# A change to a kernel

A Trainium2 kernel in raw Bass. Each change is traced through the code before it is run; then its result is given, and at the end why.

## The inputs

From the reference program:

~~~python
kernel_name = 'mk_lm_tower_d4_tok_ids256_r4_b9722d'
~~~

The reference program's inputs, by name, type and shape:

~~~text
x: int32 [4, 512]
mask_BSS_b0_1: bool [4, 512, 512]
fside_BSS_rel_dist: float32 [4, 512, 512]
L0_tok_atom_embed: float32 [100, 64]
L0_tok_neighbor_embed: float32 [100, 64]
L0_tok_w_rd: float32 [64]
L0_tok_w1: float32 [128, 64]
L0_tok_b1: float32 [64]
L0_tok_gamma: float32 [64]
L0_tok_beta: float32 [64]
L0_tok_w2: float32 [64, 64]
L0_tok_b2: float32 [64]
L0_attn_Wks: float32 [8, 64, 32]
L0_attn_Wqs: float32 [8, 64, 32]
L0_attn_Wvs: float32 [8, 64, 64]
L0_attn_Wo: float32 [8, 64, 64]
L0_ffn_gate_w: float32 [64, 16]
L0_ffn_gate_b: float32 [16]
L0_ffn_w1: float32 [16, 64, 128]
L0_ffn_b1: float32 [16, 128]
L0_ffn_w2: float32 [16, 128, 64]
L0_ffn_b2: float32 [16, 64]
L0_ffn_gamma: float32 [64]
L0_ffn_beta: float32 [64]
L1_attn_Wq: float32 [64, 64]
L1_attn_Wk: float32 [64, 64]
L1_attn_Wv: float32 [64, 64]
L1_ffn_W_gat: float32 [64, 16]
L1_ffn_att_src: float32 [4, 4]
L1_ffn_att_dst: float32 [4, 4]
L1_ffn_b_gat: float32 [16]
L1_ffn_ln_gamma: float32 [16]
L1_ffn_ln_beta: float32 [16]
L1_ffn_W1: float32 [4, 64, 128]
L1_ffn_b1: float32 [4, 128]
L1_ffn_W2: float32 [4, 128, 64]
L1_ffn_b2: float32 [4, 64]
L1_ffn_edge_index: int32 [2, 262144]
L2_attn_W_qkv: float32 [192, 64]
L2_attn_b_qkv: float32 [192]
L2_attn_kln_w: float32 [16, 1, 4]
L2_attn_kln_b: float32 [16, 1, 4]
L2_attn_vln_w: float32 [16, 1, 4]
L2_attn_vln_b: float32 [16, 1, 4]
L2_attn_W_proj: float32 [64, 64]
L2_attn_b_proj: float32 [64]
L2_ffn_router_w: float32 [8, 64]
L2_ffn_w1: float32 [8, 64, 64]
L2_ffn_b1: float32 [8, 64]
L2_ffn_w2: float32 [8, 64, 64]
L2_ffn_b2: float32 [8, 64]
L3_attn_Q: float32 [8, 32, 64]
L3_attn_K: float32 [8, 32, 64]
L3_attn_VO: float32 [8, 64, 64]
L3_ffn_ln1_w: float32 [64]
L3_ffn_ln2_w: float32 [64]
L3_ffn_wq: float32 [64, 64]
L3_ffn_wk: float32 [32, 64]
L3_ffn_wv: float32 [32, 64]
L3_ffn_wo: float32 [64, 64]
L3_ffn_router_w: float32 [8, 64]
L3_ffn_w1: float32 [8, 170, 64]
L3_ffn_w2: float32 [8, 64, 170]
L3_ffn_w3: float32 [8, 170, 64]
~~~

## The kernel

This version passes the check below. Parts that the changes do not touch are left out, as marked.

~~~python
from contextlib import ExitStack, contextmanager, nullcontext
import numpy as np
import concourse.bass as bass
from concourse import mybir
F32 = mybir.dt.float32
BF16 = mybir.dt.bfloat16
I32 = mybir.dt.int32
F8 = mybir.dt.float8e5
U8 = mybir.dt.uint8
U32 = mybir.dt.uint32
ALU = mybir.AluOpType
ACT = mybir.ActivationFunctionType
AX = mybir.AxisListType
P = 128
B, S, D = 4, 512, 64
NT = B * S // P
# ... lines 17 to 25 left out
        self.sem = ctx.enter_context(nc.semaphore(name))
        self.count = 0
class Tally:
    def __init__(self, signal, start, per=0, i=0):
        self.s, self.start, self.per, self.i, self.k = signal, start, per, i, 0
    def up(self):
        self.k += 1
        return self.s.sem
    def at(self, k):
        return self.i * self.per + (self.start + k) if self.per else self.start + k
# ... lines 36 to 42 left out
    at = {}
    a = 0
    for n, w in CONSTS.items():
        at[n] = out[:, a:a + w]
# ... lines 47 to 76 left out
def _program(nc, T, out, ctx):
# ... lines 78 to 81 left out
    vector_done = Signal(ctx, nc, "vector_done")
# ... lines 83 to 85 left out
    PS = ctx.enter_context(nc.psum_tensor("PS", [P, 8, 512], F32))
    PSh = PS[:].rearrange("p b n -> p (b n)").bitcast(BF16).rearrange("p (b n) -> p b n", b=8)
    @contextmanager
    def stage(pe=0, act=0, dve=0, pool=0, trips=1):
        per = lambda n: n if trips > 1 else 0
        marks = [(tensor_done, pe), (scalar_done, act), (vector_done, dve), (pool_done, pool)]
        with nc.Block() as block:
            made = []
            def tally(signal, n, i=0):
                t = Tally(signal, signal.count, per(n), i)
                made.append((t, n))
                return t
            def tallies(i=0):
                return [tally(s, n, i) for s, n in marks]
            yield block, tallies
        for s, n in marks:
            assert any(t.k for t, _ in made if t.s is s) == bool(n), s.sem
            for t, _ in made:
                assert t.s is not s or t.k in (0, n), (s.sem.name, t.k, n)
            s.count += n * trips
    H = sb("H", [P, NT, D])
    X = sb("X", [P, NT, D])
# ... lines 108 to 113 left out
    C, a = {}, 0
    for n, w in CONSTS.items():
        C[n] = Cc[:, a:a + w]
        a += w
    W = {}
# ... lines 119 to 123 left out
    for group, a, end in ((last_weights, 0, KEYS), (late_weights, KEYS, KEYS + EDGE)):
        for n in group:
            rows, cols = T["w_" + n].shape
# ... lines 127 to 134 left out
    ident = C["ident"]
# ... lines 136 to 138 left out
        with stage(pe=NT, act=4) as (block, tallies):
            @block.tensor
            def _(eng):
                pe, _, _, _ = tallies()
                for t in range(NT):
                    cols = slice((t % 4) * P, (t % 4 + 1) * P)
                    if width == 2 * D:
                        nc.tensor.matmul(PS[0:D, t // 4, cols], src[:, t, :], ident, start=True, stop=True)
                        nc.tensor.matmul(PS[D:2 * D, t // 4, cols], src[:, t, :], ident, start=True, stop=True, skip_group_check=True).then_inc(pe.up(), 1)
                    else:
                        nc.tensor.transpose(PS[0:width, t // 4, cols], src[:, t, :], ident).then_inc(pe.up(), 1)
            @block.scalar
            def _(eng):
                pe, act, _, _ = tallies()
                for c in range(4):
                    eng.wait_ge(tensor_done.sem, pe.at(4 * c + 4))
                    nc.scalar.copy(dst[:, c * 512:(c + 1) * 512], PS[0:width, c, :]).then_inc(act.up(), 1)
    def normalised(src, dst, eps=LN_EPS, center=True, gamma=None, beta=None, turned=None, act_fn=None, eps_out=None):
        n = 5 + 3 * center + (gamma is not None) + (beta is not None)
        with stage(act=1 + (act_fn is not None), dve=n - 0) as (block, tallies):
# ... lines 159 to 182 left out
            def _(eng):
                _, act, dve, _ = tallies()
                eng.wait_ge(vector_done.sem, dve.at(3 + 3 * center))
                nc.scalar.activation(st[:, 3, :], st[:, 2, :], ACT.Sqrt).then_inc(act.up(), 1)
                if act_fn is not None:
                    eng.wait_ge(vector_done.sem, dve.at(n))
                    nc.scalar.activation(dst[:], dst[:], act_fn).then_inc(act.up(), 1)
# ... lines 190 to 194 left out
        with stage(pe=NT, dve=nb) as (block, tallies):
            @block.tensor
            def _(eng):
                pe, _, _, _ = tallies()
                for t in range(NT):
                    o = PS[:, t // per_bank, (t % per_bank) * width:(t % per_bank + 1) * width]
                    for j, (s, w) in enumerate(srcs):
                        ins = nc.tensor.matmul(o, s[:, t * P:(t + 1) * P], w(t) if callable(w) else w, start=(j == 0), stop=(j == len(srcs) - 1))
                    ins.then_inc(pe.up(), 1)
            @block.vector
            def _(eng):
                pe, _, dve, _ = tallies()
                for c in range(nb):
                    tiles = slice(c * per_bank, (c + 1) * per_bank)
                    eng.wait_ge(tensor_done.sem, pe.at((c + 1) * per_bank))
                    p = PS[:, c, 0:per_bank * width].rearrange("p (t n) -> p t n", n=width)
                    if add is not None:
                        nc.vector.tensor_tensor(dst[:, tiles, :], p, add[:, tiles, :], ALU.add).then_inc(dve.up(), 1)
                    elif bias is not None:
                        nc.vector.tensor_tensor(dst[:, tiles, :], p, bc(bias, 1, per_bank), ALU.add).then_inc(dve.up(), 1)
                    else:
                        nc.vector.tensor_copy(dst[:, tiles, :], p).then_inc(dve.up(), 1)
    def summed(dst, x, y):
        with stage(dve=1) as (block, tallies):
            @block.vector
            def _(eng):
                _, _, dve, _ = tallies()
                nc.vector.tensor_tensor(dst[:], x[:], y[:], ALU.add).then_inc(dve.up(), 1)
    arena = sb("arena", [P, 16384])
    def part(at, shape, dt=F32, rows=P):
# ... lines 225 to 232 left out
    identh = sb("identh", [P, P], BF16)
# ... lines 234 to 269 left out
    def softmax_attention(nh, G, batch, project, vo_src, vo_of, values, dst, scale, ones=1.0, causal=False, rope=None):
        hr = P // nh
        NPAIR = nh // 2
        NV = vo_src.shape[-1] // D
        steps = [(g, c) for g in range(G) for c in range(TB)]
# ... lines 275 to 295 left out
        bank = lambda u: 2 * (number[u] % 3)
        base = {x: x.count for x in (vo_turned, vo_ready, xo_ready, proj_done, roped, qk_ready, rows_done, max_done, split_done, max_turned, max_ready, cols_done,
                                     exp_done, later_zeroed, mixed, ctx_ready, heads_out, norm_step, heads_normed, heads_added, last_added)}
        at = lambda signal, k: base[signal] + k + 1
# ... lines 300 to 314 left out
        with nc.Block() as block:
            @block.tensor
            def _(eng):
# ... lines 318 to 330 left out
                def rows(s):
# ... lines 332 to 389 left out
                turns = [n for n in range(NV)]
# ... lines 391 to 589 left out
    def linear_attention(G, batch, project, vo_src, vo_of, values, dst, eps):
# ... lines 591 to 608 left out
        bank = lambda u: 2 * (number[u] % 3)
        base = {x: x.count for x in (vo_turned, vo_ready, xo_ready, proj_done, elu_part, qk_ready, diag_done, masked, turned, keys_ready, state_done, state_ready,
                                     mixed, ctx_ready, heads_out, norm_step, heads_normed, heads_added, last_added)}
        at = lambda signal, k: base[signal] + k + 1
# ... lines 613 to 615 left out
        NV = vo_src.shape[-1] // D
# ... lines 617 to 627 left out
            def _(eng):
                for n in LATE:
                    eng.dma_start(W[n][:], held(n)).then_inc(late_in.sem, 16)
# ... lines 631 to 796 left out
            def _(eng):
                nc.gpsimd.tensor_copy(XO[:], values[:]).then_inc(xo_ready.sem, 1)
                eng.wait_ge(xo_ready.sem, at(xo_ready, 0))
                nc.gpsimd.memset(XO[:, :, D - 1:D], 1.0).then_inc(xo_ready.sem, 1)
                for n in range(2 * G - 2):
                    eng.wait_ge(heads_normed.sem, at(heads_normed, n))
                    for j in range(2):
                        b = batch(n // 2, j)
                        if 2 * n + j >= 1:
                            eng.wait_ge(heads_added.sem, at(heads_added, 2 * n + j - 1))
                        y = dst[:, b * TB:(b + 1) * TB, :]
                        nc.gpsimd.tensor_tensor(y, y, ON[:, n % 2, j, :].rearrange("p (c d) -> p c d", d=D), ALU.add).then_inc(heads_added.sem, 1)
                eng.wait_ge(heads_added.sem, at(heads_added, 4 * G - 5))
# ... lines 810 to 814 left out
        with stage(pe=1, act=1) as (block, tallies):
            @block.tensor
            def _(eng):
                pe, _, _, _ = tallies()
                for n, (l, r) in enumerate(pairs):
                    ins = nc.tensor.matmul(PS[0:D, 0, n * D:(n + 1) * D], l, r, start=True, stop=True)
                ins.then_inc(pe.up(), 1)
            @block.scalar
            def _(eng):
                pe, act, _, _ = tallies()
                eng.wait_ge(tensor_done.sem, pe.at(1))
                nc.scalar.copy(dst[:, 0:len(pairs) * D], PS[0:D, 0, 0:len(pairs) * D]).then_inc(act.up(), 1)
# ... lines 827 to 851 left out
    def experts(E, T, rows, w1, w2, act_fn, gate, base, dst, b1=None, w3=None, b2=None, store=False, aside=None, block=None, entered=None, between=None):
# ... lines 853 to 864 left out
        with nullcontext(block) as block:
            if aside is not None:
                @block.gpsimd
                def _(eng):
                    eng.wait_ge(gates_copied.sem, entered["quarter_copied"] + 2)
                    eng.wait_ge(gates_cast.sem, entered["quarter_copied"] + 2)
                    aside(eng)
            if store:
                @block.sync
                def _(eng):
                    for b in range(B):
                        eng.wait_ge(out_added.sem, a0 + b + 1)
                        eng.dma_start(out[b].rearrange("(t p) d -> p t d", p=P), dst[:, b * TB:(b + 1) * TB, :]).then_inc(written.sem, 16)
                    eng.wait_ge(written.sem, 16 * B)
            @block.tensor
            def _(eng):
                def up(n):
                    b, i = tiles[n]
                    if n >= RU:
                        eng.wait_ge(hidden_done.sem, h0 + n - RU + 1)
                    if w3 and n >= 2:
                        eng.wait_ge(mixed_done.sem, m0 + n - 1)
                    r = half(i)
                    ins = nc.tensor.matmul(PS[0:rows, up_bank(n), :], w1(i)[r], XT2[r, b * S:(b + 1) * S], start=True, stop=True)
                    if w3:
                        ins = nc.tensor.matmul(PS[0:rows, w3_bank(n), :], w3(i)[r], XT2[r, b * S:(b + 1) * S], start=True, stop=True)
                    ins.then_inc(up_done.sem, 1)
# ... lines 892 to 1039 left out
    def features(w, srcs_T, dst, scale=None, bias=None):
        rows = dst.shape[0]
        with stage(pe=4, act=4) as (block, tallies):
            @block.tensor
            def _(eng):
                pe, _, _, _ = tallies()
                for c in range(4):
                    terms = w(c) if callable(w) else [(w, srcs_T[:, c * S:(c + 1) * S])]
                    for j, (l, r) in enumerate(terms):
                        ins = nc.tensor.matmul(PS[0:rows, c, :], l, r, start=(j == 0), stop=(j == len(terms) - 1))
                    ins.then_inc(pe.up(), 1)
            @block.scalar
            def _(eng):
                pe, act, _, _ = tallies()
                for c in range(4):
                    eng.wait_ge(tensor_done.sem, pe.at(c + 1))
                    nc.scalar.activation(dst[:, c * S:(c + 1) * S], PS[0:rows, c, :], ACT.Identity,
                                         bias=0.0 if bias is None else bias, scale=1.0 if scale is None else scale).then_inc(act.up(), 1)
# ... lines 1058 to 1064 left out
    Y = sb("Y", [P, NT, D])
# ... lines 1066 to 1070 left out
    row = lambda n: W["r_" + n][:]
    NF = XT
    EPP = EDGES // P
    LOWS, HIGHS = 64, 32
# ... lines 1075 to 1099 left out
    peak = sb("peak", [P, 8])
    hits = sb("hits", [P, NT])
# ... lines 1102 to 1104 left out
    bins = sb("bins", [P, LOWS])
# ... lines 1106 to 1146 left out
    def opening():
        with nc.Block() as block:
            @block.sync
            def _(eng):
                eng.dma_start(edge_src, T["edges"][0]).then_inc(edges_in.sem, 16)
                eng.dma_start(edge_dst, T["edges"][1]).then_inc(edges_in.sem, 16)
                eng.dma_start(Cc[:], T["consts"]).then_inc(first_in.sem, 16)
                eng.wait_ge(edges_in.sem, 32)
                eng.dma_start(ADJ4, T["adj"]).then_inc(mask_in.sem, 16)
                for b in range(B):
                    eng.dma_start(by_batch(REL, b), by_batch(T["rel"], b)).then_inc(rel_in[b].sem, 16)
                for n in REST:
                    eng.dma_start(W[n][:], held(n)).then_inc(rest_in.sem, 16)
                eng.wait_ge(rest_in.sem, 16 * len(REST))
            @block.gpsimd
            def _(eng):
                v = nc.gpsimd
                eng.wait_ge(first_in.sem, 16 * (2 + len(FIRST)))
                v.tensor_copy(identh[:], ident).then_inc(made.sem, 1)
                v.tensor_scalar(notident[:], ident, -1.0, 1.0, ALU.mult, ALU.add).then_inc(made.sem, 1)
                v.tensor_copy(pickh[:], C["pick"]).then_inc(made.sem, 1)
                v.tensor_copy(causalh[:], C["causal"]).then_inc(made.sem, 1)
# ... lines 1169 to 1184 left out
            def _(eng):
# ... lines 1186 to 1203 left out
                def mask(b):
# ... lines 1205 to 1212 left out
                def joined(c):
                    tiles = slice(c * 8, (c + 1) * 8)
                    eng.wait_ge(joint_done.sem, c + 1)
                    v.tensor_tensor(Y[:, tiles, :], PS[:, 4 + c, :].rearrange("p (t n) -> p t n", n=D), bc(row("tok_b1"), 1, 8), ALU.add).then_inc(joint_out.sem, 1)
                def tokens(c):
                    tiles = slice(c * 8, (c + 1) * 8)
                    eng.wait_ge(token_done.sem, c + 1)
                    v.tensor_tensor(H[:, tiles, :], PS[:, 4 + c, :].rearrange("p (t n) -> p t n", n=D), bc(row("tok_b2"), 1, 8), ALU.add).then_inc(token_out.sem, 1)
# ... lines 1221 to 1226 left out
                v.tensor_scalar(OH[:], ids[:], C["col"][0:ATOMS], None, ALU.is_equal).then_inc(ids_hot.sem, 1)
# ... lines 1228 to 1248 left out
                v.reduce_sum(st[:, 0, :], Y[:], axis=AX.X).then_inc(spread_out.sem, 1)
# ... lines 1250 to 1253 left out
                v.tensor_tensor(tA[:], Y[:], bc(st[:, 1, :], 2, D), ALU.subtract).then_inc(spread_out.sem, 1)
# ... lines 1255 to 1258 left out
                v.reduce_sum(st[:, 2, :], tB[:], axis=AX.X).then_inc(spread_out.sem, 1)
# ... lines 1260 to 1267 left out
                v.tensor_tensor(X[:], X[:], bc(row("tok_gamma"), 1, NT), ALU.mult).then_inc(spread_out.sem, 1)
                eng.wait_ge(spread_out.sem, 9)
                v.tensor_tensor(X[:], X[:], bc(row("tok_beta"), 1, NT), ALU.add).then_inc(spread_out.sem, 1)
# ... lines 1271 to 1354 left out
            def _(eng):
# ... lines 1356 to 1358 left out
                for c in range(4):
                    eng.wait_ge(embedded.sem, c + 1)
                    nc.scalar.copy(ET[:, c * S:(c + 1) * S], PS[0:D, c, :]).then_inc(embed_out.sem, 1)
                for c in range(2):
                    eng.wait_ge(near_done.sem, c + 1)
                    nc.scalar.copy(NB[:, c * 8:(c + 1) * 8, :], PS[:, 4 + c, :].rearrange("p (t n) -> p t n", n=D)).then_inc(near_out.sem, 1)
                eng.wait_ge(keyed.sem, 5)
                def bins_out(m):
                    eng.wait_ge(binned.sem, 2 * m + 2)
                    for e in range(4):
                        own = slice(32 * e, 32 * e + 32)
                        nc.scalar.copy(counted_sets[own, 4 * m:4 * m + 4], PS[own, 6 + m % 2, :].rearrange("p (g n) -> p g n", n=P)[:, :, own]).then_inc(binned_out.sem, 1)
# ... lines 1371 to 1381 left out
                for c in range(4):
                    eng.wait_ge(lit_turned.sem, c + 1)
                    nc.scalar.copy(XT[:, c * S:(c + 1) * S], PS[0:D, c, :]).then_inc(lit_copied.sem, 1)
# ... lines 1385 to 1413 left out
    def entry(norms=(), turned=None, proj=(), gates=None, products=None, scales=(), late=False, aside=None, block=None, then=None, beside=None):
# ... lines 1415 to 1422 left out
        rows = None if turned is None else turned.shape[0]
# ... lines 1424 to 1427 left out
        bank = lambda j, h: 4 + 2 * (h if single else j)
        column = lambda t: t % 8 // 2 if single else t // 2
        with (nc.Block() if block is None else nullcontext(block)) as block:
            if aside is not None:
                @block.gpsimd
                def _(eng):
                    aside(eng)
            if late:
                @block.sync
                def _(eng):
                    eng.wait_ge(late_in.sem, 16 * len(LATE))
            @block.vector
            def _(eng):
                v = nc.vector
                def norm(m, i, q):
# ... lines 1443 to 1449 left out
                    if k == 0:
                        v.reduce_sum(st[:, 0, tq], x, axis=AX.X).then_inc(own.sem, 1)
                    elif k == 1:
                        v.scalar_tensor_tensor(out=tA[:, tq], in0=bc(st[:, 0, tq], 2, D), scalar=-1.0 / D, in1=x, op0=ALU.mult, op1=ALU.add).then_inc(own.sem, 1)
                    elif k == 2:
                        eng.wait_ge(norm_roots[q].sem, root + 1)
                        v.reduce_sum(st[:, 2, tq], tB[:, tq], axis=AX.X).then_inc(own.sem, 1)
# ... lines 1457 to 1559 left out
                        when[h]["both"] = did(h, v.tensor_tensor(g, g, m, ALU.add))
# ... lines 1561 to 1565 left out
                        when[h]["both"] = did(h, v.tensor_tensor(g, g, term((i - 8) // 2), ALU.subtract))
# ... lines 1567 to 1582 left out
            def _(eng):
                if norms:
                    nc.scalar.activation(idle[:, 0:1], C["eps"][:, 0:1], ACT.Sqrt).then_inc(table_set.sem, 1)
                for k in range(NS + 3):
                    for q in reversed(range(4)):
# ... lines 1588 to 1596 left out
                        if i == energy + 1:
                            eng.wait_ge(norm_steps[q].sem, nv[q] + first[n] + i)
                            nc.scalar.activation(st[:, 3, tq], st[:, 2, tq], ACT.Sqrt, bias=C["eps"][:, 0:1] if m.eps == LN_EPS else C["eps"][:, 1:2], scale=1.0 / D).then_inc(norm_roots[q].sem, 1)
                if products is not None:
                    eng.wait_ge(products_done.sem, p0 + 1)
                    nc.scalar.copy(products[1][:, 0:len(products[0]) * D], PS[0:D, 7, 0:len(products[0]) * D]).then_inc(products_copied.sem, 1)
                if gates is not None:
                    nc.scalar.activation(idle[:, 1:2], C["eps"][:, 0:1], ACT.Exp).then_inc(table_set.sem, 1)
                if turned is not None:
                    for q in range(4):
                        eng.wait_ge(tiles_turned.sem, t0 + q + 1)
                        nc.scalar.copy(turned[:, q * S:(q + 1) * S], PS[0:rows, q, :]).then_inc(turned_copied.sem, 1)
# ... lines 1609 to 1617 left out
                def gates_out():
                    for q in (0, 2):
                        eng.wait_ge(quarter_gates.sem, y0 + q + 1)
                        nc.scalar.copy(GT2[:, q * S:(q + 1) * S], PS[:, 4 + q, :]).then_inc(gates_copied.sem, 1)
# ... lines 1622 to 1701 left out
    C4 = 4
    HV, SV = 16, 20
# ... lines 1704 to 1708 left out
    OHsT = part(2560, [2, C4, P // 2]).bitcast(BF16)
    OHdT = part(3072, [2, C4, P // 2]).bitcast(BF16)
# ... lines 1711 to 1714 left out
    hatt = tBf[:, 384:448].rearrange("p (c v) -> p c v", c=C4)
    masks = sb("masks", [P, 4, C4, 2, 16], BF16)
    masksT = sb("masksT", [P, 2, P], BF16)
    away = sb("away", [P, 16 * (HV + 4)], BF16)
    vals = sb("vals", [P, 2, C4, SV])
    tabS = sb("tabS", [P, 3, HV, NT], BF16)
    tabD = sb("tabD", [P, 3, 4, NT], BF16)
    hn = sb("hn", [P, NT, 16])
    anode = sb("anode", [P, 2, NT, 4])
# ... lines 1724 to 1729 left out
    ones8 = sb("ones8", [8, P])
    lone = sb("lone", [P, HV])
    lone_att = sb("lone_att", [P, 4])
# ... lines 1733 to 1744 left out
    def vector_steps(steps, waits={}):
        with stage(dve=len(steps)) as (block, tallies):
            @block.vector
            def _(eng):
                _, _, dve, _ = tallies()
                for f in steps:
                    f(nc.vector).then_inc(dve.up(), 1)
                    eng.wait_ge(vector_done.sem, dve.at(dve.k))
    zeros_made = Signal(ctx, nc, "zeros_made")
    last_exps = Signal(ctx, nc, "last_exps")
    last_spread = Signal(ctx, nc, "last_spread")
    share_steps = Signal(ctx, nc, "share_steps")
# ... lines 1757 to 1762 stand in the diff
        for k, name in ((0, "g_att_src"), (1, "g_att_dst")):
            steps.append(lambda v, name=name: v.tensor_tensor(R[:, :, 0:16], hn[:], bc(row(name), 1, NT), ALU.mult))
            steps.append(lambda v, k=k: v.reduce_sum(anode[:, k], h4(), axis=AX.X))
        for tab, src, n in ((tabS, hn[:], HV), (tabD, anode[:, 1], 4)):
            src, rest = src.rearrange("p t v -> p v t"), R[:, :, 0:n].rearrange("p t v -> p v t")
            steps.append(lambda v, tab=tab, src=src: v.tensor_copy(tab[:, 0], src))
            steps.append(lambda v, tab=tab, src=src, rest=rest: v.tensor_tensor(rest, src, tab[:, 0], ALU.subtract))
# ... lines 1770 to 1783 stand in the diff
                _, _, dve, _ = tallies()
# ... lines 1785 to 1811 stand in the diff
                many, each = turns
                with eng.Fori(0, many) as i:
                    with eng.If(i * (each * span) + base < n):
                        with eng.Fori(0, each) as k:
                            with eng.If(i * (each * span) + k * span + base < n):
                                f(i * each + k)
    def graph_lists():
        per = 4
        with nc.Block() as block:
            @block.vector
            def _(eng):
                v = nc.vector
                n = eng.value_load(trips[0:1, 0:1], min_val=0, max_val=EPP)
                def f(r):
                    w = lambda k: eng.wait_ge(drawn.sem, r * per + (2 * AHEAD + k))
                    at = bass.ds((r + AHEAD) * 8, 8)
                    v.max(best[:], undrawn).then_inc(drawn.sem, 1)
                    w(1)
                    v.tensor_copy(spare[:], best[:]).then_inc(drawn.sem, 1)
                    v.match_replace(undrawn, best[:], undrawn, GONE).then_inc(drawn.sem, 1)
                    w(3)
# ... lines 1833 to 1845 stand in the diff
            def _(eng):
                pe, _, dve, _ = tallies()
                eng.wait_ge(tensor_done.sem, pe.at(1))
                nc.vector.reduce_max(peakT[0:6, 0:1], PS[0:6, 5, 0:P], axis=AX.X).then_inc(dve.up(), 1)
# ... lines 1850 to 1858 stand in the diff
        iota = bc(C["iota"], 1, C4)
        hi = bc(C["hi"], 1, C4)
        return [
            lambda: v.tensor_tensor(OHs[:, par2], iota, bc(srclo[:, at], 2, P), ALU.is_equal),
# ... lines 1863 to 1867 left out
        at = bass.ds(i * 16, 16)
# ... lines 1869 to 1877 left out
    def graph_zeros(eng):
# ... lines 1879 to 1883 left out
        for a, n, k in ((0, HV, 0), (16 * HV, 4, 1)):
            v.tensor_scalar(away[:, a:a + 16 * n].rearrange("p (v h) -> p v h", h=16), bc(C["own"][:, 16 * k:16 * k + 16], 1, n), NEG, None, ALU.mult).then_inc(zeros_made.sem, 1)
# ... lines 1886 to 1893 left out
    Yf = Y[:].rearrange("p a b -> p (a b)")
    sOHs = NBf[:, 0:512].bitcast(BF16).rearrange("p (a c n) -> p a c n", a=2, c=C4)
    sOHd = part(10688, [4, C4, P])
    smasks = NBf[:, 512:768].bitcast(BF16).rearrange("p (a c k h) -> p a c k h", a=4, c=C4, k=2)
# ... lines 1898 to 1900 left out
    hots_made = Signal(ctx, nc, "step_hots_made")
    hots_turned = Signal(ctx, nc, "step_hots_turned")
    hots_copied = Signal(ctx, nc, "step_hots_copied")
# ... lines 1904 to 1911 left out
    def step_hots(v, t):
        at = slice(t * C4, (t + 1) * C4)
# ... lines 1914 to 1917 left out
        v.tensor_tensor(smasks[:, t % 4, :, 1], hi, bc(skeys[:, 3, at], 2, 16), ALU.is_equal).then_inc(hots_made.sem, 1)
# ... lines 1919 to 1931 left out
    def graph_sums():
        def at(i, s, back, k, per):
            return i * (4 * per) + ((s - back + LAG) * per + k)
# ... lines 1935 to 1937 left out
        with nc.Block() as block:
            @block.tensor
            def _(eng):
                def f(i):
                    for s in range(4):
# ... lines 1943 to 1964 left out
                        for c in range(C4):
                            rows = slice(32 * c, 32 * c + 32)
# ... lines 1967 to 1970 left out
            def _(eng):
                def f(i):
                    for s in range(4):
                        eng.wait_ge(g_tensor.sem, at(i, s, 0, 1, PS_))
                        nc.scalar.copy(masksT[:, s % 2], PSh[:, 5, C4 * P:(C4 + 1) * P]).then_inc(g_scalar.sem, 1)
                        nc.scalar.copy(OHsT[:, s % 2], PSh[:, 5, 0:C4 * P].rearrange("p (c n) -> p c n", n=P)).then_inc(g_scalar.sem, 1)
                        nc.scalar.copy(OHdT[:, s % 2], PS[:, 6, :].rearrange("p (c n) -> p c n", n=P)).then_inc(g_scalar.sem, 1)
                        eng.wait_ge(g_vector.sem, at(i, s, 0, 9, VS))
                        nc.scalar.activation(vals[:, (s - 1) % 2, :, HV:SV], sm[5], ACT.Exp).then_inc(g_scalar.sem, 1)
                trip(eng, f)
            @block.gpsimd
            def _(eng):
                def f(i):
                    for s in range(4):
                        eng.wait_ge(g_vector.sem, at(i, s, 0, 1, VS))
                        eng.wait_ge(g_tensor.sem, at(i, s, 1, 2, PS_))
                        m = masks[:, (s - 2) % 4, :, 1].unsqueeze(3).to_broadcast([P, C4, 16, SV])
                        x = vals[:, (s - 2) % 2].unsqueeze(2).to_broadcast([P, C4, 16, SV])
                        nc.gpsimd.tensor_tensor(spread[:, (s - 2) % 2], m, x, ALU.mult).then_inc(g_pool.sem, 1)
                trip(eng, f)
            @block.vector
            def _(eng):
                v = nc.vector
                def f(i):
                    for s in range(4):
# ... lines 1996 to 2004 left out
                        weight = x[:, :, HV:SV].unsqueeze(3).to_broadcast([P, C4, 4, 4])
                        feats = x[:, :, 0:HV].rearrange("p c (h e) -> p c h e", e=4)
# ... lines 2007 to 2010 left out
                        step(v.reduce_max(x, PS[:, 0:C4, 0:16 * (HV + 4)].rearrange("p c (v h) -> p c v h", h=16), axis=AX.X))
                        own()
                        step(v.tensor_tensor(hatt, x[:, :, 0:HV], bc(row("g_att_src"), 1, C4), ALU.mult))
                        step(v.tensor_tensor(sm[2], x[:, :, HV:SV], bc(peakB[:, 0:4], 1, C4), ALU.add))
                        own()
                        step(v.reduce_sum(sm[1], hatt.rearrange("p c (h e) -> p c h e", e=4), axis=AX.X))
                        step(leaky(v, sm[4], sm[2]))
                        own()
                        step(v.tensor_tensor(sm[1], sm[1], x[:, :, HV:SV], ALU.add))
# ... lines 2020 to 2030 left out
    def graph_end():
        own, alone = R[:, :, 0:16], R[:, :, 16:32]
        heads = lambda x: x.rearrange("p t (h e) -> p t h e", e=4)
        up4 = lambda x: x.unsqueeze(3).to_broadcast([P, NT, 4, 4])
        feats = agg[:, :, 0:HV]
# ... lines 2036 to 2038 left out
        with nc.Block() as block:
            @block.sync
            def _(eng):
                for n in LAST:
                    eng.dma_start(W[n][:], held(n)).then_inc(last_in.sem, 16)
# ... lines 2044 to 2059 stand in the diff
                    else:
                        eng.wait_ge(edges_spread.sem, t + 1)
                    for c in range(C4):
# ... lines 2063 to 2082 stand in the diff
                for t in range(STEPS - 3, STEPS):
                    sums(t)
            @block.gpsimd
            def _(eng):
                for t in range(STEPS - 1):
                    eng.wait_ge(weights_used.sem, t + 1)
                    if t >= 2:
                        eng.wait_ge(edges_summed.sem, t - 1)
                    nc.gpsimd.tensor_tensor(spread[:, t % 2], smasks[:, t % 4, :, 1].unsqueeze(3).to_broadcast([P, C4, 16, SV]),
                                            vals[:, t % 2].unsqueeze(2).to_broadcast([P, C4, 16, SV]), ALU.mult).then_inc(edges_spread.sem, 1)
# ... lines 2093 to 2102 stand in the diff
                eng.wait_ge(share_steps.sem, 8)
                nc.scalar.activation(sg[:, 1], sg[:, 0], ACT.Exp).then_inc(last_exps.sem, 1)
                nc.scalar.activation(sl[:, 1], sl[:, 0], ACT.Exp).then_inc(last_exps.sem, 1)
                eng.wait_ge(scores_made.sem, STEPS)
                nc.scalar.activation(vals[:, (STEPS - 1) % 2, :, HV:SV], sm[5], ACT.Exp).then_inc(weights_made.sem, 1)
                nc.scalar.activation(idle[:, 0:1], C["eps"][:, 0:1], ACT.Sqrt).then_inc(table_set.sem, 1)
                eng.wait_ge(feature_steps.sem, 9)
                nc.scalar.activation(st[:, 2, :], s1, ACT.Sqrt, bias=C["eps"][:, 0:1], scale=1.0 / 16).then_inc(feature_root.sem, 1)
            @block.vector
            def _(eng):
# ... lines 2113 to 2128 left out
                def taken(t, between):
                    x = vals[:, t % 2]
                    d = x[:, :, HV:SV]
# ... lines 2132 to 2134 left out
                    v.reduce_max(x, PS[:, 0:C4, 0:16 * (HV + 4)].rearrange("p c (v h) -> p c v h", h=16), axis=AX.X).then_inc(values_taken.sem, 1)
                    between(0)
                    eng.wait_ge(values_taken.sem, t + 1)
                    chain(v.tensor_tensor(hatt, x[:, :, 0:HV], bc(row("g_att_src"), 1, C4), ALU.mult))
# ... lines 2139 to 2141 left out
                    chain(v.reduce_sum(sm[1], hatt.rearrange("p c (h e) -> p c h e", e=4), axis=AX.X))
# ... lines 2143 to 2150 left out
                def weighted(t):
# ... lines 2152 to 2154 left out
                    v.tensor_tensor(f, f, x[:, :, HV:SV].unsqueeze(3).to_broadcast([P, C4, 4, 4]), ALU.mult).then_inc(weights_used.sem, 1)
# ... lines 2156 to 2169 left out
                for t in range(1, STEPS):
                    taken(t - 1, lambda k: None)
                    if 2 <= t + 1 < STEPS:
                        eng.wait_ge(hots_turned.sem, t)
# ... lines 2174 to 2180 left out
                share(v.tensor_tensor(sl[:, 1], sl[:, 1], bc(hits[:], 2, 4), ALU.mult))
# ... lines 2182 to 2185 left out
                v.tensor_tensor(spread[:, (STEPS - 1) % 2], smasks[:, (STEPS - 1) % 4, :, 1].unsqueeze(3).to_broadcast([P, C4, 16, SV]),
                                x.unsqueeze(2).to_broadcast([P, C4, 16, SV]), ALU.mult).then_inc(last_spread.sem, 1)
                shared()
                share(v.tensor_tensor(heads(alone), heads(bc(lone[:], 1, NT)), up4(sl[:, 1]), ALU.mult))
                share(v.tensor_tensor(extra, sl[:, 1], sg[:, 1], ALU.add))
                share(v.reduce_sum(mean_beta, row("g_ln_beta").rearrange("p (h e) -> p e h", e=4), axis=AX.X))
# ... lines 2192 to 2197 left out
                v.tensor_tensor(feats, last(slice(0, HV)), own, ALU.add).then_inc(feature_steps.sem, 1)
                v.tensor_tensor(extra, last(slice(HV, SV)), extra, ALU.add).then_inc(feature_steps.sem, 1)
# ... lines 2200 to 2203 left out
                feat(v.tensor_tensor(feats, feats, bc(row("g_b_gat"), 1, NT), ALU.add))
                feat(v.reduce_sum(s0, feats, axis=AX.X))
                feat(v.scalar_tensor_tensor(out=feats, in0=bc(s0, 2, 16), scalar=-1.0 / 16, in1=feats, op0=ALU.mult, op1=ALU.add))
                feat(v.tensor_tensor(own, feats, feats, ALU.mult))
                feat(v.reduce_sum(s1, own, axis=AX.X))
                assert n_feat[0] == 9
                feat(v.tensor_tensor(feats, feats, bc(row("g_ln_gamma"), 1, NT), ALU.mult))
# ... lines 2211 to 2213 left out
                feat(v.reduce_sum(sg[:, 0], feats.rearrange("p t (h e) -> p t e h", e=4), axis=AX.X))
                feat(v.scalar_tensor_tensor(out=L16[:, :, 0:4], in0=sg[:, 0], scalar=0.25, in1=bc(mean_beta, 1, NT), op0=ALU.mult, op1=ALU.add))
        table_set.count += 1
    def l1_ffn():
# ... lines 2218 to 2224 stand in the diff
        then = {}
        with nc.Block() as block:
            entry(gates=(4, None), block=block, then=then)
            experts(4, 4, P, lambda e: w("f1_w1")[:, e // 2 * P:(e // 2 + 1) * P], lambda e: w("f1_w2")[:, e * D:(e + 1) * D],
# ... lines 2229 to 2252 left out
    def kv_weights(eng):
# ... lines 2254 to 2259 left out
        for x, names in ((wkv, (w("a2_wk"), w("a2_wv"))), (bkv, (row("a2_bk"), row("a2_bv")))):
# ... lines 2261 to 2268 left out
        for x, names in ((gkv, ("a2_kln_w", "a2_vln_w")), (tkv, ("a2_kln_b", "a2_vln_b"))):
            for k, name in enumerate(names):
                step(v.tensor_copy(x[:, k * D:(k + 1) * D], row(name)))
    def l2_attn():
# ... lines 2273 to 2278 left out
        with nc.Block() as block:
# ... lines 2280 to 2333 left out
            def _(eng):
# ... lines 2335 to 2347 left out
                nc.scalar.activation(idle[:, 0:1], C["eps"][:, 0:1], ACT.Gelu).then_inc(table_set.sem, 1)
                for q in range(B):
                    eng.wait_ge(mix_done.sem, q + 1)
                    nc.scalar.copy(MB[:, q, :], PS[0:D, 2 * q, D:2 * D]).then_inc(mix_out.sem, 1)
                    if q >= 1:
                        eng.wait_ge(bias_added.sem, q)
                        nc.scalar.activation(Y[:, quarter(q - 1)], Y[:, quarter(q - 1)], ACT.Gelu).then_inc(lit_heads.sem, 1)
                eng.wait_ge(bias_added.sem, B)
                nc.scalar.activation(Y[:, quarter(B - 1)], Y[:, quarter(B - 1)], ACT.Gelu).then_inc(lit_heads.sem, 1)
            @block.gpsimd
            def _(eng):
                nc.gpsimd.tensor_tensor(H[:], H[:], X[:], ALU.add).then_inc(skip_added.sem, 1)
                for q in range(B - 1):
                    z = KVC[:, quarter(q)]
                    eng.wait_ge(kv_steps[q].sem, LAST)
                    nc.gpsimd.tensor_tensor(z, z, bc(gkv, 1, TB), ALU.mult).then_inc(kv_affine[q].sem, 1)
                    eng.wait_ge(kv_affine[q].sem, 1)
                    nc.gpsimd.tensor_tensor(z, z, bc(tkv, 1, TB), ALU.add).then_inc(kv_affine[q].sem, 1)
            @block.vector
            def _(eng):
                v = nc.vector
                def step(k, q):
# ... lines 2370 to 2375 left out
                    if k == 1:
                        eng.wait_ge(kv_roots[q].sem, 1)
                        v.reduce_sum(chan[:, 0, tq], four(KVS, q), axis=AX.X).then_inc(own.sem, 1)
# ... lines 2379 to 2387 left out
                def masked_(q):
                    eng.wait_ge(kv_met.sem, q + 1)
                    v.tensor_tensor(KVm[:, q, :], PS[0:D, 2 * q, 0:D], C["heads"][0:D], ALU.mult).then_inc(kv_masked.sem, 1)
                def biased(q):
                    eng.wait_ge(heads_mixed.sem, q + 1)
                    v.tensor_tensor(Y[:, quarter(q)], PS[:, 2 * q + 1, 0:TB * D].rearrange("p (t n) -> p t n", n=D), bc(row("a2_bp"), 1, TB), ALU.add).then_inc(bias_added.sem, 1)
                def summed_(q):
                    eng.wait_ge(lit_heads.sem, q + 1)
                    v.tensor_tensor(H[:, quarter(q)], H[:, quarter(q)], Y[:, quarter(q)], ALU.add).then_inc(l2_summed.sem, 1)
# ... lines 2397 to 2428 left out
    def l3_ffn():
# ... lines 2430 to 2437 left out
        with nc.Block() as block:
            entry([Norm(X, R, eps=1e-6, center=False, gamma=row("f3_ln2"), plus=(Y, H, X))], turned=XT2[:],
                  proj=[(w("f3_router"), 8, L16[:, :, 0:8], None)], gates=(8, 1e-9), block=block, then=then)
            F = 114
# ... lines 2442 to 2451 left out
def laid_out(i):
# ... lines 2453 to 2464 left out
    W = {}
# ... lines 2466 to 2503 left out
    NF, F = 12, 114
    rows = lambda a: np.pad(a.reshape(-1, D), ((0, NF * F - 8 * 170), (0, 0))).reshape(NF, F, D)
# ... lines 2506 to 2519 left out
def kernel(**inputs):
# ... lines 2521 to 2524 left out
    T = {n: nc.dram_tensor("in_" + n, list(a.shape), mybir.dt.from_np(a.dtype), kind="ExternalInput").ap() for n, a in arrays.items()}
# ... lines 2526 to 2529 left out
~~~

## The check

Each version is built for the chip and then run in the instruction-level simulator with its race detector on. The run must end, and the outputs must be finite and agree with the reference within bounds. A version can fail by a data race, a semaphore race, a deadlock, NaN or inf, wrong values, a read of memory that it has not written, or a refusal by the build. The simulator fills memory that was never written with NaN and refuses most reads of bytes that still belong to an earlier tile.

## Change 1, to the kernel above

~~~diff
--- before.py
+++ after.py
@@ -1757,6 +1757,26 @@
     feature_steps = Signal(ctx, nc, "feature_steps")
     feature_root = Signal(ctx, nc, "feature_root")
     first_hots = Signal(ctx, nc, "first_one_hots")
+    OHsT0 = Y[:].rearrange("p a b -> p (a b)")[:, 256:512].bitcast(BF16).rearrange("p (c n) -> p c n", n=P)
+    OHdT0 = Y[:].rearrange("p a b -> p (a b)")[:, 512:768].bitcast(BF16).rearrange("p (c n) -> p c n", n=P)
+    masksT0 = Y[:].rearrange("p a b -> p (a b)")[:, 768:832].bitcast(BF16)
+    def turned_hots(eng, t):
+        eng.wait_ge(hots_made.sem, t + 1)
+        if t:
+            eng.wait_ge(hots_copied.sem, 3 * t)
+        for c in range(C4):
+            nc.tensor.transpose(PSh[:, 5, c * P:(c + 1) * P], sOHs[:, t % 2, c], identh[:])
+        nc.tensor.transpose(PSh[:, 5, C4 * P:(C4 + 1) * P], smasks[:, t % 4].rearrange("p c k h -> p (c k h)"), identh[:])
+        for c in range(C4):
+            ins = nc.tensor.transpose(PS[:, 6, c * P:(c + 1) * P], sOHd[:, t % 4, c], ident)
+        ins.then_inc(hots_turned.sem, 1)
+    hot_copies = lambda t: (OHsT[:, t % 2], OHdT[:, t % 2], masksT[:, t % 2]) if t else (OHsT0, OHdT0, masksT0)
+    def copied_hots(eng, t):
+        hots, hotd, mask = hot_copies(t)
+        eng.wait_ge(hots_turned.sem, t + 1)
+        nc.scalar.copy(mask, PSh[:, 5, C4 * P:(C4 + 1) * P]).then_inc(hots_copied.sem, 1)
+        nc.scalar.copy(hots, PSh[:, 5, 0:C4 * P].rearrange("p (c n) -> p c n", n=P)).then_inc(hots_copied.sem, 1)
+        nc.scalar.copy(hotd, PS[:, 6, :].rearrange("p (c n) -> p c n", n=P)).then_inc(hots_copied.sem, 1)
     def graph_nodes():
         h4 = lambda: R[:, :, 0:16].rearrange("p t (h e) -> p t h e", e=4)
         steps = []
@@ -1770,14 +1790,18 @@
             steps.append(lambda v, tab=tab, rest=rest: v.tensor_copy(tab[:, 1], rest))
             steps.append(lambda v, tab=tab, rest=rest: v.tensor_tensor(rest, rest, tab[:, 1], ALU.subtract))
             steps.append(lambda v, tab=tab, rest=rest: v.tensor_copy(tab[:, 2], rest))
+        steps.append(lambda v: v.reduce_max(peak[:, 0:4], anode[:, 0].rearrange("p t h -> p h t"), axis=AX.X))
+        steps.append(lambda v: v.memset(ones8[:], 1.0))
         with stage(pe=1, act=1, dve=len(steps)) as (block, tallies):
             @block.tensor
             def _(eng):
                 pe, _, _, _ = tallies()
+                turned_hots(eng, 0)
                 nc.tensor.matmul(PS[:, 4, 0:16 * SV], OHd[:, 1, 0, :], spread[:, 0, 0].rearrange("p h v -> p (h v)"), start=True, stop=True, skip_group_check=True).then_inc(pe.up(), 1)
             @block.scalar
             def _(eng):
                 _, act, _, _ = tallies()
+                copied_hots(eng, 0)
                 nc.scalar.activation(PS[:, 0:4, 0:16 * (HV + 4)], vals[:, 0, 0, 0:1].unsqueeze(1).to_broadcast([P, 4, 16 * (HV + 4)]), ACT.Copy).then_inc(act.up(), 1)
             @block.vector
             def _(eng):
@@ -1785,27 +1809,6 @@
                 for f in steps:
                     f(nc.vector).then_inc(dve.up(), 1)
                     eng.wait_ge(vector_done.sem, dve.at(dve.k))
-    def graph_lone():
-        with stage(pe=2, dve=3) as (block, tallies):
-            @block.tensor
-            def _(eng):
-                pe, _, _, _ = tallies()
-                for k in range(3):
-                    ins = nc.tensor.matmul(PS[:, 7, 0:HV], identh[:, P - 1:P].to_broadcast([P, P]), tabS[:, k, :, NT - 1], start=(k == 0), stop=(k == 2))
-                ins.then_inc(pe.up(), 1)
-                for b in range(2):
-                    ins = nc.tensor.matmul(PS[b * D:(b + 1) * D, 5, 0:NT], bins[:], C["bins"][:, b * NT:(b + 1) * NT], start=True, stop=True, skip_group_check=bool(b))
-                ins.then_inc(pe.up(), 1)
-            @block.vector
-            def _(eng):
-                pe, _, dve, _ = tallies()
-                eng.wait_ge(tensor_done.sem, pe.at(1))
-                nc.vector.tensor_copy(lone[:], PS[:, 7, 0:HV]).then_inc(dve.up(), 1)
-                eng.wait_ge(vector_done.sem, dve.at(1))
-                nc.vector.tensor_tensor(hatt[:, 0], lone[:], row("g_att_src"), ALU.mult).then_inc(dve.up(), 1)
-                eng.wait_ge(tensor_done.sem, pe.at(2))
-                nc.vector.tensor_copy(hits[:], PS[:, 5, 0:NT]).then_inc(dve.up(), 1)
-        vector_steps([lambda v: v.reduce_sum(lone_att[:], hatt[:, 0].rearrange("p (h e) -> p h e", e=4), axis=AX.X)])
     def counted(eng, n, least, base, turns, span, f):
         with eng.Fori(0, 1) as o:
             with eng.If(o * span + least < n):
@@ -1833,13 +1836,17 @@
                     v.tensor_copy(drawn_keys[:, at], spare[:]).then_inc(drawn.sem, 1)
                 counted(eng, n, 8 * AHEAD, 8 * AHEAD, (16, 16), 8, f)
     def graph_peaks():
-        vector_steps([lambda v: v.reduce_max(peak[:, 0:4], anode[:, 0].rearrange("p t h -> p h t"), axis=AX.X),
-                      lambda v: v.memset(ones8[:], 1.0)])
-        with stage(pe=2, dve=4) as (block, tallies):
+        with stage(pe=4, dve=8) as (block, tallies):
             @block.tensor
             def _(eng):
                 pe, _, dve, _ = tallies()
                 nc.tensor.transpose(PS[0:6, 5, 0:P], peak[:, 0:6], ident).then_inc(pe.up(), 1)
+                for k in range(3):
+                    ins = nc.tensor.matmul(PS[:, 7, 0:HV], identh[:, P - 1:P].to_broadcast([P, P]), tabS[:, k, :, NT - 1], start=(k == 0), stop=(k == 2))
+                ins.then_inc(pe.up(), 1)
+                for b in range(2):
+                    ins = nc.tensor.matmul(PS[b * D:(b + 1) * D, 7, 256:256 + NT], bins[:], C["bins"][:, b * NT:(b + 1) * NT], start=True, stop=True, skip_group_check=True)
+                ins.then_inc(pe.up(), 1)
                 eng.wait_ge(vector_done.sem, dve.at(2))
                 nc.tensor.matmul(PS[:, 6, 0:6], ones8[0:6, :], peakT[0:6, 8:14], start=True, stop=True).then_inc(pe.up(), 1)
             @block.vector
@@ -1850,9 +1857,16 @@
                 eng.wait_ge(vector_done.sem, dve.at(1))
                 nc.vector.tensor_scalar(peakT[0:6, 8:14], ident[0:6, 0:6], peakT[0:6, 0:1], None, ALU.mult).then_inc(dve.up(), 1)
                 eng.wait_ge(tensor_done.sem, pe.at(2))
+                nc.vector.tensor_copy(lone[:], PS[:, 7, 0:HV]).then_inc(dve.up(), 1)
+                eng.wait_ge(tensor_done.sem, pe.at(4))
                 nc.vector.tensor_copy(peakB[:, 0:6], PS[:, 6, 0:6]).then_inc(dve.up(), 1)
                 eng.wait_ge(vector_done.sem, dve.at(3))
+                nc.vector.tensor_tensor(hatt[:, 0], lone[:], row("g_att_src"), ALU.mult).then_inc(dve.up(), 1)
+                eng.wait_ge(vector_done.sem, dve.at(4))
                 nc.vector.tensor_tensor(trips[:], peakB[:, 4:5], peakB[:, 5:6], ALU.max).then_inc(dve.up(), 1)
+                nc.vector.tensor_copy(hits[:], PS[:, 7, 256:256 + NT]).then_inc(dve.up(), 1)
+                eng.wait_ge(vector_done.sem, dve.at(5))
+                nc.vector.reduce_sum(lone_att[:], hatt[:, 0].rearrange("p (h e) -> p h e", e=4), axis=AX.X).then_inc(dve.up(), 1)
     VS, PS_, AS, LS = 13, 3, 4, 1
     def one_hots(v, t, par2, par4):
         at = bass.ds(t * C4, C4) if not isinstance(t, int) else slice(t * C4, (t + 1) * C4)
@@ -2044,16 +2058,6 @@
                 eng.wait_ge(last_in.sem, 16 * len(LAST))
             @block.tensor
             def _(eng):
-                def turns(t):
-                    eng.wait_ge(hots_made.sem, t + 1)
-                    if t:
-                        eng.wait_ge(hots_copied.sem, 3 * t)
-                    for c in range(C4):
-                        nc.tensor.transpose(PSh[:, 5, c * P:(c + 1) * P], sOHs[:, t % 2, c], identh[:])
-                    nc.tensor.transpose(PSh[:, 5, C4 * P:(C4 + 1) * P], smasks[:, t % 4].rearrange("p c k h -> p (c k h)"), identh[:])
-                    for c in range(C4):
-                        ins = nc.tensor.transpose(PS[:, 6, c * P:(c + 1) * P], sOHd[:, t % 4, c], ident)
-                    ins.then_inc(hots_turned.sem, 1)
                 def sums(t):
                     if t == STEPS - 1:
                         eng.wait_ge(last_spread.sem, 1)
@@ -2063,20 +2067,22 @@
                         ins = nc.tensor.matmul(PS[:, 4, 0:16 * SV], sOHd[:, t % 4, c], spread[:, t % 2, c].rearrange("p h v -> p (h v)"), start=False, stop=False, skip_group_check=True)
                     ins.then_inc(edges_summed.sem, 1)
                 def values(t):
+                    hots, hotd, mask = hot_copies(t)
                     eng.wait_ge(hots_copied.sem, 3 * t + 3)
                     if t:
                         eng.wait_ge(values_taken.sem, t)
                     for c in range(C4):
                         for k in range(3):
-                            nc.tensor.matmul(PS[:, c, 0:16 * HV], OHsT[:, t % 2, c], tabS[:, k].rearrange("p v h -> p (v h)"), start=(k == 0), stop=False, skip_group_check=True)
+                            nc.tensor.matmul(PS[:, c, 0:16 * HV], hots[:, c], tabS[:, k].rearrange("p v h -> p (v h)"), start=(k == 0), stop=False, skip_group_check=True)
                         for k in range(3):
-                            nc.tensor.matmul(PS[:, c, 16 * HV:16 * (HV + 4)], OHdT[:, t % 2, c], tabD[:, k].rearrange("p v h -> p (v h)"), start=False, stop=False, skip_group_check=True)
+                            nc.tensor.matmul(PS[:, c, 16 * HV:16 * (HV + 4)], hotd[:, c], tabD[:, k].rearrange("p v h -> p (v h)"), start=False, stop=False, skip_group_check=True)
                     for c in range(C4):
                         rows = slice(32 * c, 32 * c + 32)
-                        ins = nc.tensor.matmul(PS[:, c, 0:16 * (HV + 4)], masksT[rows, t % 2, :], away[rows], start=False, stop=True, skip_group_check=True)
+                        ins = nc.tensor.matmul(PS[:, c, 0:16 * (HV + 4)], mask[rows], away[rows], start=False, stop=True, skip_group_check=True)
                     ins.then_inc(values_met.sem, 1)
                 for t in range(STEPS):
-                    turns(t)
+                    if t:
+                        turned_hots(eng, t)
                     if t >= 3:
                         sums(t - 3)
                     values(t)
@@ -2093,10 +2099,8 @@
             @block.scalar
             def _(eng):
                 for t in range(STEPS):
-                    eng.wait_ge(hots_turned.sem, t + 1)
-                    nc.scalar.copy(masksT[:, t % 2], PSh[:, 5, C4 * P:(C4 + 1) * P]).then_inc(hots_copied.sem, 1)
-                    nc.scalar.copy(OHsT[:, t % 2], PSh[:, 5, 0:C4 * P].rearrange("p (c n) -> p c n", n=P)).then_inc(hots_copied.sem, 1)
-                    nc.scalar.copy(OHdT[:, t % 2], PS[:, 6, :].rearrange("p (c n) -> p c n", n=P)).then_inc(hots_copied.sem, 1)
+                    if t:
+                        copied_hots(eng, t)
                     if t >= 1:
                         eng.wait_ge(scores_made.sem, t)
                         nc.scalar.activation(vals[:, (t - 1) % 2, :, HV:SV], sm[5], ACT.Exp).then_inc(weights_made.sem, 1)
@@ -2218,7 +2222,6 @@
         entry([Norm(H, X)], turned=XT2[:], proj=[(w("g_w"), 16, hn, None)], aside=graph_zeros, beside=first_edges)
         graph_nodes()
         graph_peaks()
-        graph_lone()
         graph_lists()
         graph_sums()
         graph_end()
~~~

### Trace

1. The hunks in order.
- H1: new views `OHsT0`, `OHdT0`, `masksT0` in `Y` (flat fp32 columns 256:512, 512:768, 768:832); helpers `turned_hots` (banks 5, 6; `hots_made`, `hots_copied`, `hots_turned`), `hot_copies`, `copied_hots`.
- H2: `graph_nodes` gains two VectorE steps (`peak`, `ones8`), `turned_hots(eng, 0)` on TensorE, `copied_hots(eng, 0)` on ScalarE.
- H3: `graph_lone` removed.
- H4: `graph_peaks` becomes `pe=4, dve=8`; TensorE gains the `lone` and `hits` matmuls, both in bank 7.
- H5: VectorE reads for `lone`, `hatt`, `hits`, `lone_att`.
- H6: `turns` removed from `graph_end`.
- H7: `values(t)` reads `hot_copies(t)`; step 0 turns nothing.
- H8: ScalarE copies only for t >= 1.
- H9: the call `graph_lone()` removed.

2. Shapes in H1. `Y` is [128, 16, 64] fp32, 1024 columns. Columns 256:512 give 512 bf16, viewed [128, 4, 128], equal to `OHsT[:, t % 2]` (64 fp32 = 128 bf16 per c). `OHdT0` is the same. Columns 768:832 give 128 bf16, as `masksT[:, s]`. The ranges are disjoint and 4-byte aligned. ScalarE writes them in `graph_nodes`; `values(0)` reads them after `hots_copied >= 3`. Does anything overwrite them in between? `Yf` is another view of `Y`; its uses, and the definitions of `OHd`, `spread`, `skeys`, are in lines left out.

3. `turned_hots(eng, 0)` in `graph_nodes`. It waits `hots_made >= 1`. `step_hots` increments it, but its call for t = 0 is left out; `beside=first_edges` and `first_hots` are the only printed hints, so no deadlock is claimed from here. Banks: TensorE writes 5, then 6, increments `hots_turned` on the last transpose, then writes bank 4. ScalarE waits `hots_turned >= 1`, reads 5 and 6, then writes banks 0 to 3. The Trainium skill, "PSUM — Partial Sum Buffer", states that matmuls start and complete in program order, so the one increment covers the bank 5 writes too. The bank 4 matmul can overlap only with ScalarE on other banks, and the VectorE steps touch no PSUM. No conflict arises here.

4. Semaphore counts in `graph_end`. After `graph_nodes`: `hots_turned` = 1, `hots_copied` = 3. `values(0)` waits 3, already met. t = 1: `turned_hots` waits `hots_copied >= 3`, raises `hots_turned` to 2; `copied_hots` waits 2, raises to 6; `values(1)` waits 6. t = 2 waits 6, then 9. The last t waits 3t and 3t + 3. Totals equal the old ones. The VectorE wait `hots_turned >= t` at t = 1 is now met at block entry; it protects `sOHs` of step t - 1 against transposes that finished blocks earlier. The counts agree.

5. H2 VectorE steps. `reduce_max` reads `anode[:, 0]`, written by an earlier step, and each step is followed by `wait_ge(vector_done.sem, dve.at(dve.k))`. `dve=len(steps)` is taken after the appends, so the tally assert holds.

6. `graph_peaks` tallies. TensorE increments: 1 transpose (bank 5), 2 `lone` group (bank 7, columns 0:16), 3 `hits` pair (bank 7, columns 256:272), 4 final matmul (bank 6). VectorE increments: 1 `reduce_max`, 2 `tensor_scalar`, 3 `lone`, 4 `peakB`, 5 `hatt`, 6 `trips`, 7 `hits`, 8 `lone_att`. Four and eight match `stage(pe=4, dve=8)`, so the build asserts pass.

7. Deadlock? The final matmul waits `dve.at(2)`; VectorE ops 1 and 2 need only `pe.at(1)` and `dve.at(1)`. VectorE then waits `pe.at(2)` and `pe.at(4)`, both reachable. There is no cycle.

8. Bank 7 accumulation. The `lone` group has `start=(k == 0)` and ends at k = 2 before the `hits` matmuls begin with `start=True`. A first matmul clears bits, not data, so columns 0:16 keep the finished sum. The two `hits` matmuls write partitions 0:64 and 64:128, different quadrants. Values survive.

9. Bank 7 ordering. Is the read of `lone` ordered against the `hits` writes? The read is
`eng.wait_ge(tensor_done.sem, pe.at(2))` then `nc.vector.tensor_copy(lone[:], PS[:, 7, 0:HV])`.
`pe.at(2)` is the increment of the `lone` group. The next TensorE instructions are
`nc.tensor.matmul(PS[b * D:(b + 1) * D, 7, 256:256 + NT], ...)` for b = 0, 1, with no wait before them; their increment is number 3. VectorE never waits for 3 before this read; the wait for `pe.at(4)` stands after it. TensorE does not wait for `dve.at(3)` either; its only wait is `dve.at(2)`, placed after the pair.
Is there an indirect order? The read follows VectorE op 2, which descends from `pe.at(1)` only. The final matmul follows both op 2 and the pair, but the read does not follow the final matmul. So no semaphore chain connects the pair and the read, in either direction.
The read covers all 128 partitions of bank 7, bytes 0 to 63; the writes cover all four quadrants, bytes 1024 to 1087. The Trainium skill, "PSUM — Partial Sum Buffer", states that two engines on one bank and quadrant collide even at disjoint columns, and that guarding goes by bank, not address. In the removed `graph_lone` the same read was safe because the `hits` pair wrote bank 5. The move to bank 7 leaves an unordered TensorE write against a VectorE read in one bank.

10. Remaining reads in H5. `peakB` reads bank 6 after `pe.at(4)`. `hatt` waits `dve.at(3)` for `lone`; `trips` waits `dve.at(4)` for `peakB`; `hits` reads bank 7 after `pe.at(4)`, which covers increment 3; `lone_att` waits `dve.at(5)` for `hatt[:, 0]`. The `reduce_max` on bank 5 runs beside TensorE writes to bank 7, a different bank. `tabS` comes from the previous block. All are ordered.

11. Waits removed with `graph_lone` and the old `vector_steps`: each reappears in step 10 or step 5, with the separation of step 9 as the one loss. In H7, `mask[rows]` starts at partitions 0, 32, 64, 96 as `masksT[rows, t % 2, :]` did, and the dtype stays bf16.

12. Weighing. The build has no printed cause to refuse. The unseen points, the t = 0 increment of `hots_made` and other users of `Y`, give no evidence of a fault. The bank 7 pair in `graph_peaks` lacks any ordering on every schedule; in time the small matmuls probably finish before VectorE reaches the read, so detection depends on the detector judging by semaphore order and by bank. It is met early, before any overwrite of `Y` could show as wrong values. The forecast is a data race, a PSUM bank conflict on bank 7 at the `lone` copy.

Verdict before the run: it fails with a data race (chance of passing: 22 in 100).

### Result

The version failed with a data race.

~~~text
PsumBankConflict: PSUM bank conflict (core 0): DVE READ(PS) and the earlier PE WRITE(PS) both use PSUM bank 7, partitions 0-31, and nothing orders them: the earlier instruction is PE instruction #1856 and engine DVE is only synchronized with PE instructions through #1855.
Prior Instruction I-4711 :  PE Matmult out=[dt.float32@PS_set+3840:[[4096, 64], [1, 16]]] in=[dt.float32@Cc_set+1762:[[1828, 128], [1, 16]], dt.float32@bins_set:[[64, 128], [1, 64]]] start_tensor_calc=True stop_tensor_calc=True tile_size=(128, 64) tile_position=(0, 0) 
Current Instruction I-4722 : DVE TensorCopy wait:S[tensor_done]>=3 out=[dt.float32@lone_set:[[16, 128], [1, 16]]] in=[dt.float32@PS_set+3584:[[4096, 128], [1, 16]]]  update:S[vector_done]++1
~~~

## Trying a fix

Step 9 found this fault. PE #1856 is the b = 0 `hits` matmul at offset 3840 (bank 7, column 256). I-4722 is the `lone` copy at offset 3584; its wait `tensor_done` >= 3 is `pe.at(2)`, covering PE only through #1855. The read must follow increment 3.

~~~diff
--- before.py
+++ after.py
@@ -1857,5 +1857,5 @@
                 eng.wait_ge(vector_done.sem, dve.at(1))
                 nc.vector.tensor_scalar(peakT[0:6, 8:14], ident[0:6, 0:6], peakT[0:6, 0:1], None, ALU.mult).then_inc(dve.up(), 1)
-                eng.wait_ge(tensor_done.sem, pe.at(2))
+                eng.wait_ge(tensor_done.sem, pe.at(3))
                 nc.vector.tensor_copy(lone[:], PS[:, 7, 0:HV]).then_inc(dve.up(), 1)
                 eng.wait_ge(tensor_done.sem, pe.at(4))
~~~

Increment 3 sits on the last `hits` matmul, so the `lone` copy follows both writes to bank 7; the later TensorE write is in bank 6. The pair waits for nothing from VectorE, so no cycle arises, and the tallies stay 4 and 8. The `hits` starts clear bits but leave columns 0:16 intact. What remains is a fault that the race hid, chiefly another user of `Y` in left-out lines before `values(0)`. Chance of passing: 80 in 100.

The patched version passed the check.

The run confirms the prediction: waiting for `pe.at(3)` removes the conflict, and no second fault appeared in the simulator; the patched version was not run on a chip. The patch cures the fault. It gives up only the overlap of the `lone` copy with the `hits` pair. Writing the pair to spare columns of bank 6, read only after `pe.at(4)`, would be another place to mend by the printed lines, untested.

## Why change 1 failed

The deciding rule stands in the Trainium skill, "PSUM — Partial Sum Buffer": accesses by two engines to one bank and quadrant must be ordered, even at disjoint columns. In the removed `graph_lone` the wait for the `lone` group's own increment, there `pe.at(1)`, was enough because the `hits` pair wrote bank 5.

By the same page, a chip raises `PSUM_COLLISION` and may read wrong data when the two overlap in time; this was not run on a chip.

The trace in hindsight. Step 9 decided it, and it holds: the missing order and the rule by bank are both there. The result settles step 12's doubt about whether the detector judges by semaphore order and by bank.

Steps 2 and 3 rested on left-out lines, the other users of `Y` and the t = 0 increment of `hots_made`. The patched version changes only the one wait and passed, so in the simulator neither gave a deadlock or wrong values. Step 12's remark that the small matmuls "probably finish before VectorE reaches the read" was a guess about timing that no run measured. The trace named no second fault, and none appeared.

To carry over. When a matmul output moves into a PSUM bank that another engine reads or writes in the same block, check that each of that engine's accesses to the bank is ordered against every TensorE write to the same bank and quadrant, even where the columns are disjoint.
